# A change to a kernel

A Trainium2 kernel in raw Bass. Each change is traced through the code before it is run; then its result is given, and at the end why.

## The inputs

From the reference program:

~~~python
kernel_name = 'mk_recurrent_d1_jaxref_r4_8a3611'
~~~

The reference program's inputs, by name, type and shape:

~~~text
L0_attn_x: float32 [1, 4096, 256]
L0_attn_time_decay: float32 [256]
L0_attn_time_first: float32 [256]
L0_attn_time_mix_k: float32 [1, 1, 256]
L0_attn_time_mix_v: float32 [1, 1, 256]
L0_attn_time_mix_r: float32 [1, 1, 256]
L0_attn_Wk: float32 [256, 256]
L0_attn_Wv: float32 [256, 256]
L0_attn_Wr: float32 [256, 256]
L0_attn_Wo: float32 [256, 256]
L0_ffn_cn_w1: float32 [256, 256]
L0_ffn_cn_b1: float32 [256]
L0_ffn_cn_w2: float32 [256, 128]
L0_ffn_cn_b2: float32 [128]
L0_ffn_cn_w3: float32 [128, 64]
L0_ffn_cn_b3: float32 [64]
L0_ffn_cn_w4: float32 [64, 1]
L0_ffn_cn_b4: float32 [1]
L0_ffn_gc_w1: float32 [256, 128]
L0_ffn_gc_b1: float32 [128]
L0_ffn_gc_w2: float32 [128, 64]
L0_ffn_gc_b2: float32 [64]
L0_ffn_gc_w3: float32 [64, 1]
L0_ffn_gc_b3: float32 [1]
L0_ffn_adaptive_range: float32 [1]
~~~

## The kernel

This version passes the check below. Parts that the changes do not touch are left out, as marked.

~~~python
from contextlib import ExitStack
import concourse.bass as bass
from concourse import mybir
F32 = mybir.dt.float32
F32R = mybir.dt.float32r
ALU = mybir.AluOpType
ACT = mybir.ActivationFunctionType
AX_X = mybir.AxisListType.X
P = 128
EXP_LN_SET = "natural_log_exp_and_others"
LN_EPS = 1e-5
NEG_INF = -1e38
BASE_COUPLING = 0.1
CYCLES = 3
AHEAD = CYCLES
NET_LAG = (-AHEAD, 0, 1)
MIX_LAG = -1
WKV_LAG = 0
Y_LAG = 1
OUT_LAG = 2
TANH_RING = AHEAD + 1
DECAY, FIRST, MIX, CN_B1, CN_B2, CN_B3, CN_B4, GC_B1, GC_B2, GC_B3, RANGE, SIGN, NVEC = (
    0, 2, 4, 10, 12, 13, 14, 15, 16, 17, 18, 19, 20)
class Slot:
    def __init__(self, tiles, base, reg=None):
        self.tiles, self.base, self.reg = tiles, base, reg
    def live(self, lag):
        return 0 <= self.base - lag < self.tiles
    def count(self, lag, per_tile, k=0):
        const = per_tile * (self.base - lag) + k
        if self.reg is None:
            return max(0, min(const, per_tile * self.tiles))
        assert const > 0
        return self.reg * per_tile + const
    def round(self, chain, per_round, k=0):
        const = per_round * (self.base - max(NET_LAG[chain], 0) + 1) + k
        return const if self.reg is None else self.reg * per_round + const
    def tile(self, lag):
        return self.base - lag if self.reg is None else self.reg + (self.base - lag)
def rwkv_coupled_ffn(nc, x, vec, wk_t, wv_t, wr_t, wo_t, cn_w1, cn_w2, cn_w3, cn_w4, gc_w1, gc_w2, gc_w3, out):
    T, C = x.shape
    M = C // P
    TN = 512
    NT = T // TN
    SUB = TN // P
    D2 = cn_w2.shape[1]
    D3 = cn_w3.shape[1]
    SLOTS = NT + OUT_LAG
    LOOPS = ((OUT_LAG + 1, NT - AHEAD), (NT - AHEAD, NT + MIX_LAG))
# ... lines 50 to 52 left out
    with ExitStack() as ctx:
        def sb(name, *shape):
            return ctx.enter_context(nc.sbuf_tensor(name, [P, *shape], F32))
        def sb_split(name, *shape):
            return [ctx.enter_context(nc.sbuf_tensor(f"{name}_{part}", [P, *shape], F32R))
                    for part in ("high", "low")]
        def sem(name):
            return ctx.enter_context(nc.semaphore(name))
# ... lines 61 to 95 left out
        kv = sb("kv", 2, M, TN)
        r_tanh = sb("r_tanh", M, TN)
        rel = sb("rel", M, TN)
        ex = sb("ex", 4, M, TN)
        STATE_Y, TOKEN_Y, STATE_W, TOKEN_W = range(4)
# ... lines 101 to 115 left out
        o_tanh = sb("o_tanh", SUB, C)
        gate = sb("gate", SUB, C)
        resid = sb("resid", SUB, C)
        w_g1 = y[:, :, 0:D2]
        last_resid = mixed[:, 0, :, :].rearrange("p m t -> p (m t)").rearrange("p (s c) -> p s c", c=C)
        XS = 4
        x_stage = ex[:, :, :, :].rearrange("p a m t -> p a (m t)").rearrange("p a (s c) -> p a s c", c=C)
        xn_stage = kv[:, :, :, :].rearrange("p a m t -> p a (m t)").rearrange("p a (s c) -> p a s c", c=C)
        ps = ctx.enter_context(nc.psum_tensor("ps", [P, 8, TN], F32))
        KVR_BANK = 2 * CYCLES
        GLOBAL_BANK = 2
        def banks_by_token(first):
            return ps[:, first:first + 2, :].rearrange("p b t -> p (b t)").rearrange("p (s c) -> p s c", c=C)
        tok = banks_by_token(KVR_BANK)
# ... lines 130 to 165 left out
        s_relu = sem("output_exponents_done")
# ... lines 167 to 185 left out
        s_g1 = [sem(f"h1_done_{c}") for c in range(CYCLES)]
        s_g2 = [sem(f"h2_done_{c}") for c in range(CYCLES)]
        s_g3 = [sem(f"h3_done_{c}") for c in range(CYCLES)]
        s_th = [sem(f"tanh_done_{c}") for c in range(CYCLES)]
        s_cs = [sem(f"coupling_done_{c}") for c in range(CYCLES)]
        s_mul = [sem(f"turn_done_{c}") for c in range(CYCLES)]
        s_st = [sem(f"state_done_{c}") for c in range(CYCLES)]
        s_tp = sem("out_transposed")
        s_ot = sem("o_tanh_done")
        s_gate = sem("gate_done")
        s_proj = sem("out_projected")
        s_z = sem("gated_done")
        s_xr = sem("residual_loaded")
        s_xl = sem("last_residual_loaded")
        s_add = sem("sum_done")
        s_out = sem("out_stored")
        def last_round(chain, per_round, k):
            assert chain == 1
            return per_round * (NT + 1) + k
        def half_tile(h):
            return slice(h * TN // 2, (h + 1) * TN // 2)
        NET_ORDER = (2, 0, 1)
        def run_slots(eng, slot_body, drain=None):
            for j in range(LOOPS[0][0]):
                slot_body(Slot(NT, j))
            for first, end in LOOPS:
                with eng.Fori(0, end - first) as i:
                    slot_body(Slot(NT, first, i))
            if drain:
                drain(*(Slot(NT, j) for j in range(LOOPS[-1][1], SLOTS)))
            else:
                for j in range(LOOPS[-1][1], SLOTS):
                    slot_body(Slot(NT, j))
        def xt_cols(slot, lag, first=1):
            if slot.reg is None:
                at = (slot.base - lag) * TN + first
                return xt[:, :, at:at + TN]
            return xt[:, :, bass.ds(slot.reg * TN + ((slot.base - lag) * TN + first), TN)]
        def coupling_of(s, lag):
            if s.reg is None:
                return tanh_0[:, s.tile(lag) % TANH_RING, :]
            return tanh_0[:, :, :].rearrange("p r t -> p (r t)")[
                :, bass.ds((s.tile(lag) % TANH_RING) * TN, TN)]
        def is_last(s, lag):
            return s.reg is None and s.tile(lag) == NT - 1
        def wkv_of(s, lag):
            return num if is_last(s, lag) else y
        def reciprocal_of(s):
            return den if is_last(s, Y_LAG) else rec
        def projected_tile(s):
            return banks_by_token(4) if is_last(s, OUT_LAG) else tok
        def turned_tile(s):
            if s.live(NET_LAG[0]):
                return tok
            return banks_by_token(0)
        def prologue_cols(t):
            return xt[:, :, 1 + t * TN:1 + (t + 1) * TN]
        def source(slot, cycle, lag):
            return xt_cols(slot, lag) if cycle == 0 else state[cycle - 1][:, :, :]
        MIX_AFTER = 2
        PROLOGUE_NET = {1: [(0, 0)], 2: [(0, 1)], 3: [(0, 2)], 4: [(1, 0)], 5: [(1, 1)], 6: [(1, 2)],
                        7: [(2, 0), (2, 1), (2, 2)]}
        block = ctx.enter_context(nc.Block())
        @block.sync
        def _(sp):
            def rows(w):
                return w.rearrange("(k p) n -> p k n", p=P)
            def load_x(g):
                if g >= XS:
                    sp.wait_ge(s_xn_v, g - XS + 1)
                    sp.wait_ge(s_xn_s, 2 * (g - XS + 1))
                    sp.wait_ge(s_xn_p, g - XS + 1)
                sp.dma_start(x_stage[:, g % XS, :, :], x_tiles[g]).then_inc(s_x[g % XS], 16)
            def load_w(dst, src, loaded):
                sp.dma_start(dst, src).then_inc(loaded, 16)
            for h in range(2):
                sp.dma_start(x_stage[:, 0, 2 * h:2 * h + 2, :], x_tiles[0, :, 2 * h:2 * h + 2, :]
                             ).then_inc(s_x0[h], 16)
            sp.dma_start(vecs[:, :], vec).then_inc(s_vec, 16)
            load_x(1)
            load_w(w_c1[:, :, :], rows(cn_w1), s_wc)
            load_x(2)
            load_w(w_c2[:, :, :], rows(cn_w2), s_wc)
            load_x(3)
            load_w(w_c3[:, :], cn_w3, s_wc)
            load_w(w_c4[0:D3, :], cn_w4, s_wc)
            load_x(4)
            load_w(w_g1[:, :, :], rows(gc_w1), s_wg)
            load_w(w_g2[:, :], gc_w2, s_wg)
            load_w(w_g3[0:D3, :], gc_w3, s_wg)
            load_x(5)
            for i, w in enumerate((wk_t, wv_t, wr_t)):
                load_w(w_kvr[:, i, :, :], rows(w), s_wt)
            load_x(6)
            load_w(w_o[:, :, :], rows(wo_t), s_wt)
            load_x(7)
            def slot_body(s):
                if s.live(OUT_LAG):
                    sp.wait_ge(s_out, s.count(OUT_LAG, 16))
                    sp.dma_start(resid[:, :, :], x_tiles[s.tile(OUT_LAG)]).then_inc(s_xr, 16)
                    sp.wait_ge(s_add, s.count(OUT_LAG, 1, 1))
                    sp.dma_start(out_tiles[s.tile(OUT_LAG)], resid[:, :, :]).then_inc(s_out, 16)
            def drain(a, b, c):
                slot_body(a)
                sp.wait_ge(s_kvr, 6 * NT)
                sp.dma_start(last_resid, x_tiles[NT - 1]).then_inc(s_xl, 16)
                slot_body(b)
                for h in range(2):
                    sp.wait_ge(s_add, NT + h)
                    sp.dma_start(out_tiles[NT - 1, :, 2 * h:2 * h + 2, :],
                                 last_resid[:, 2 * h:2 * h + 2, :]).then_inc(s_out, 16)
            run_slots(sp, slot_body, drain)
            sp.wait_ge(s_out, 16 * (NT + 1))
        @block.gpsimd
        def _(pool):
            nc.gpsimd.memset(ident[:, :], 0.0).then_inc(s_zero, 1)
            pool.wait_ge(s_zero, 1)
            nc.gpsimd.affine_select(out=ident[:, :], in_=ident[:, :], compare_op=ALU.not_equal, fill=1.0,
                                    base=0, pattern=[[-1, P]], channel_multiplier=1).then_inc(s_ident, 1)
            nc.gpsimd.memset(xt[:, :, 0:1], 0.0).then_inc(s_init, 1)
            nc.gpsimd.memset(opq[:, 0, :, 0:1], NEG_INF).then_inc(s_init, 1)
            nc.gpsimd.memset(opq[:, 1:3, :, 0:1], 0.0).then_inc(s_init, 1)
            pool.wait_ge(s_init, 3)
            nc.gpsimd.memset(power[:, :], -0.5).then_inc(s_power, 1)
            pool.wait_ge(s_power, 1)
            def inverse_std(g):
                pool.wait_ge(s_mv, SUB * (g + 1))
                nc.gpsimd.tensor_scalar(var_eps[:, g, :], meanvar[:, g, :, 1], 1.0, LN_EPS, ALU.mult,
                                        ALU.add).then_inc(s_ve, 1)
                pool.wait_ge(s_ve, g + 1)
                nc.gpsimd.tensor_tensor(rstd[:, g, :], var_eps[:, g, :], power[:, :], ALU.pow).then_inc(s_rstd, 1)
            def difference(s):
                if s.live(MIX_LAG):
                    pool.wait_ge(s_mix, s.count(MIX_LAG, 3 * M))
                    nc.gpsimd.tensor_tensor(diff[:, :, :], xt_cols(s, MIX_LAG), xt_cols(s, MIX_LAG, 0),
                                            ALU.subtract).then_inc(s_diff, 1)
            inverse_std(0)
            for g in range(NT):
                if 1 <= g < NT - 1:
                    inverse_std(g + 1)
                pool.wait_ge(s_shift, g + 1)
                if g >= 2:
                    pool.wait_ge(s_xt, M * (g - 1))
                nc.gpsimd.tensor_scalar(xn_stage[:, g % 2, 1, :], x_stage[:, g % XS, 1, :], rstd[:, g, 1:2],
                                        shift[:, g, 1:2], ALU.mult, ALU.add).then_inc(s_xn_p, 1)
                if g == 0:
                    inverse_std(1)
                if g == MIX_AFTER:
                    pool.wait_ge(s_xe, M)
                    difference(Slot(NT, MIX_LAG))
            pool.wait_ge(s_xe, M * NT)
            def slot_body(s):
                difference(s)
                if s.live(OUT_LAG) and s.live(OUT_LAG - 1):
                    pool.wait_ge(s_xr, s.count(OUT_LAG, 16, 16))
                    pool.wait_ge(s_z, s.count(OUT_LAG, 2, 2))
                    nc.gpsimd.tensor_tensor(resid[:, :, :], gate[:, :, :], resid[:, :, :],
                                            ALU.add).then_inc(s_add, 1)
            run_slots(pool, slot_body)
        @block.scalar
        def _(act):
# ... lines 347 to 349 left out
            def gelu1(c, round_start, chunks=range(M)):
                for m in chunks:
                    act.wait_ge(s_h1[c], round_start(c, M, m + 1))
                    nc.scalar.activation(h1[c][:, m, :], ps[:, 2 * c + m, :], ACT.Gelu,
                                         bias=vecs[:, CN_B1 + m:CN_B1 + m + 1]).then_inc(s_g1[c], 1)
            def gelu2(c, round_start):
                act.wait_ge(s_h2[c], round_start(c, 1, 1))
                nc.scalar.activation(h2[c][:, :], ps[:, 2 * c, :], ACT.Gelu,
                                     bias=vecs[:, CN_B2:CN_B2 + 1]).then_inc(s_g2[c], 1)
            def gelu3(c, round_start):
                act.wait_ge(s_h3[c], round_start(c, 1, 1))
                nc.scalar.activation(h3[c][0:D3, :], ps[0:D3, 2 * c + 1, :], ACT.Gelu,
                                     bias=vecs[0:D3, CN_B3:CN_B3 + 1]).then_inc(s_g3[c], 1)
            def tanh_logit(c, round_start, dst):
                act.wait_ge(s_lg[c], round_start(c, 1, 1))
                nc.scalar.activation(dst, ps[:, 2 * c, :], ACT.Tanh, scale=0.5,
                                     bias=half_b4[:, :]).then_inc(s_th[c], 1)
            def prologue_round(c, per_round, k):
                return k
            def normalise(g):
                act.wait_ge(s_shift, g + 1)
                if g >= 2:
                    act.wait_ge(s_xt, M * (g - 1))
                for k in range(SUB // 2, SUB):
                    nc.scalar.activation(xn_stage[:, g % 2, k, :], x_stage[:, g % XS, k, :], ACT.Identity,
                                         bias=shift[:, g, k:k + 1], scale=rstd[:, g, k:k + 1]
                                         ).then_inc(s_xn_s, 1)
            def store_xt(g):
                for m in range(M):
                    act.wait_ge(s_xt, M * g + m + 1)
                    nc.scalar.activation(xt[:, m, 1 + g * TN:1 + (g + 1) * TN], ps[:, KVR_BANK + m, :],
                                         ACT.Identity, accum_out=tile_sums[:, m, g:g + 1]).then_inc(s_xe, 1)
# ... lines 382 to 389 left out
            def store_k(s, m):
                act.wait_ge(s_kvr, s.count(WKV_LAG, 6, m + 1))
                act.wait_ge(s_rel, s.count(WKV_LAG, 1))
                nc.scalar.copy(kv[:, 0, m, :], ps[:, KVR_BANK + m, :]).then_inc(s_kv, 1)
            act.wait_ge(s_gp, 1)
            nc.scalar.activation(g_h1[:, :], ps[:, GLOBAL_BANK, 0:1], ACT.Gelu,
# ... lines 396 to 408 left out
            for c in range(1, CYCLES):
                act.wait_ge(s_th[c], 1)
            def coupling(s, c):
                lag = max(NET_LAG[c], 0)
                if s.live(lag):
                    if c == 0:
                        act.wait_ge(s_th[0], max(1, s.base - AHEAD + 2) + (0 if s.reg is None else s.reg))
                        factor = coupling_of(s, 0)
                    else:
                        act.wait_ge(s_th[c], s.round(c, 1, 1))
                        factor = coup[c][:, :]
                    nc.scalar.activation(factor, factor, ACT.Identity, scale=beta[:, :],
                                         bias=alpha[:, :]).then_inc(s_cs[c], 1)
            def store_v(s, m):
                if s.live(WKV_LAG):
                    act.wait_ge(s_kvr, s.count(WKV_LAG, 6, M + m + 1))
                    act.wait_ge(s_bv, s.count(WKV_LAG, 1))
                    nc.scalar.copy(kv[:, 1, m, :], ps[:, KVR_BANK + m, :]).then_inc(s_kv, 1)
            def log_den(s):
                if s.live(Y_LAG):
                    act.wait_ge(s_den, s.count(Y_LAG, 1, 1))
                    if not is_last(s, Y_LAG):
                        act.wait_ge(s_y, s.count(Y_LAG, 1))
                    nc.scalar.activation(reciprocal_of(s)[:, :, :], den[:, :, :], ACT.Ln).then_inc(s_ln, 1)
            def reciprocal(s):
                if s.live(Y_LAG):
                    act.wait_ge(s_ln, s.count(Y_LAG, 1, 1))
                    nc.scalar.activation(reciprocal_of(s)[:, :, :], reciprocal_of(s)[:, :, :], ACT.Exp,
                                         scale=-1.0).then_inc(s_rec, 1)
            def output_exponents(s):
                if s.live(WKV_LAG):
                    act.wait_ge(s_rel, s.count(WKV_LAG, 1, 1))
                    for m in range(M):
                        nc.scalar.activation(ex[:, STATE_Y, m, :], rel[:, m, :], ACT.Relu, scale=-1.0,
                                             bias=vecs[:, FIRST + m:FIRST + m + 1]).then_inc(s_relu, 1)
                        nc.scalar.activation(ex[:, TOKEN_Y, m, :], rel[:, m, :], ACT.Relu,
                                             bias=neg_first[:, m:m + 1]).then_inc(s_relu, 1)
            def store_r(s):
                if s.live(WKV_LAG):
                    for m in range(M):
                        act.wait_ge(s_kvr, s.count(WKV_LAG, 6, 2 * M + m + 1))
                        act.wait_ge(s_numr, s.count(WKV_LAG, 1))
                        nc.scalar.copy(r_tanh[:, m, :], ps[:, KVR_BANK + m, :]).then_inc(s_r, 1)
            def exponentials(s):
                if s.live(WKV_LAG):
                    for i, (kind, scale) in enumerate(((STATE_W, 1.0), (TOKEN_W, -1.0))):
                        act.wait_ge(s_arg, s.count(WKV_LAG, 2 * M, M * (i + 1)))
                        nc.scalar.activation(ex[:, kind, :, :], ex[:, kind, :, :], ACT.Exp,
                                             scale=scale).then_inc(s_ex, 1)
                    act.wait_ge(s_relu, s.count(WKV_LAG, 2 * M, 2 * M))
                    nc.scalar.activation(ex[:, 0:2, :, :], ex[:, 0:2, :, :], ACT.Exp, scale=-1.0).then_inc(s_ex, 1)
            def tanh_r(s):
                if s.live(WKV_LAG):
                    act.wait_ge(s_r, s.count(WKV_LAG, M, M))
                    nc.scalar.activation(r_tanh[:, :, :], r_tanh[:, :, :], ACT.Tanh, scale=0.5).then_inc(s_rt, 1)
            def tanh_out(s):
                if s.live(OUT_LAG):
                    for h in range(2):
                        act.wait_ge(s_tp, s.count(OUT_LAG, 2, h + 1))
                        act.wait_ge(s_gate, s.count(OUT_LAG, 2))
                        nc.scalar.activation(o_tanh[:, 2 * h:2 * h + 2, :], turned_tile(s)[:, 2 * h:2 * h + 2, :],
                                             ACT.Tanh, scale=0.5).then_inc(s_ot, 1)
            def exp_session(s):
                if s.live(WKV_LAG) or s.live(Y_LAG):
                    nc.scalar.preload_act_table_set(EXP_LN_SET)
                    store_v(s, 0)
                    log_den(s)
                    store_v(s, 1)
                    reciprocal(s)
                    output_exponents(s)
                    store_r(s)
                    exponentials(s)
                    nc.scalar.preload_act_table(ACT.Gelu)
            def slot_body(s):
                nets = [c for c in NET_ORDER if s.live(NET_LAG[c])]
                if s.base > 0:
                    for m in range(M):
                        store_k(s, m)
                coupling(s, 0)
                exp_session(s)
                for c in (2, 0):
                    if c in nets:
                        gelu1(c, s.round)
                tanh_out(s)
                if 1 in nets:
                    gelu1(1, s.round)
                tanh_r(s)
                for layer in (gelu2, gelu3):
                    for c in nets:
                        layer(c, s.round)
                for c in nets:
                    if c == 0:
                        act.wait_ge(s_mul[0], s.count(0, 1))
                    elif s.live(c):
                        act.wait_ge(s_mul[c], s.count(c, 1, 1))
                    tanh_logit(c, s.round, coup[c][:, :] if c else coupling_of(s, NET_LAG[0]))
                for c in (2, 1):
                    coupling(s, c)
            def drain(a, b, c):
# ... lines 508 to 514 left out
                tanh_out(a)
                gelu3(1, a.round)
                gelu2(2, a.round)
                act.wait_ge(s_mul[1], NT - 1)
                tanh_logit(1, a.round, coup[1][:, :])
                coupling(a, 1)
                gelu3(2, a.round)
                exp_session(b)
                gelu1(1, last_round, (0,))
                tanh_r(a)
                act.wait_ge(s_mul[2], NT - 2)
                tanh_logit(2, a.round, coup[2][:, :])
                gelu1(1, last_round, (1,))
                coupling(a, 2)
                gelu2(1, last_round)
                tanh_out(b)
                gelu3(1, last_round)
                act.wait_ge(s_mul[1], NT)
                tanh_logit(1, last_round, coup[1][:, :])
                for h in range(2):
                    act.wait_ge(s_th[1], last_round(1, 1, 1))
                    act.wait_ge(s_mul[2], NT - 1)
                    nc.scalar.activation(coup[2][:, half_tile(h)], coup[1][:, half_tile(h)], ACT.Identity,
                                         scale=beta[:, :], bias=alpha[:, :]).then_inc(s_cs[2], 1)
                tanh_out(c)
            run_slots(act, slot_body, drain)
        @block.vector
        def _(dve):
            V = nc.vector
            dve.wait_ge(s_vec, 16)
            V.tensor_scalar(neg_first[:, :], vecs[:, FIRST:FIRST + M], -1.0, None, ALU.mult).then_inc(s_const, 1)
            V.tensor_scalar(half_b4[:, :], vecs[:, CN_B4:CN_B4 + 1], 0.5, None, ALU.mult).then_inc(s_const, 1)
            V.tensor_scalar(half_g3[:, :], vecs[:, GC_B3:GC_B3 + 1], 0.5, None, ALU.mult).then_inc(s_const, 1)
            V.tensor_tensor(range_sign[:, :], vecs[:, RANGE:RANGE + 1], vecs[:, SIGN:SIGN + 1],
                            ALU.mult).then_inc(s_const, 1)
            V.tensor_scalar(base_sign[:, :], vecs[:, SIGN:SIGN + 1], BASE_COUPLING, None,
                            ALU.mult).then_inc(s_const, 1)
            dve.wait_ge(s_const, 4)
            V.tensor_scalar(beta[:, :], range_sign[:, :], 0.3, None, ALU.mult).then_inc(s_const, 1)
            dve.wait_ge(s_decay, 1)
            V.tensor_scalar(decay[:, :], decay_pos[:, :], -1.0, None, ALU.mult).then_inc(s_const, 1)
            def tile_stats(g):
                if g:
# ... lines 558 to 565 left out
            def tile_shift(g):
                dve.wait_ge(s_rstd, g + 1)
                V.scalar_tensor_tensor(out=shift[:, g, :], in0=meanvar[:, g, :, 0], scalar=-1.0,
                                       in1=rstd[:, g, :], op0=ALU.mult, op1=ALU.mult).then_inc(s_shift, 1)
            def mix(s, projections=range(3)):
                if s.live(MIX_LAG):
                    prev = xt_cols(s, MIX_LAG, 0)
                    dve.wait_ge(s_diff, s.count(MIX_LAG, 1, 1))
                    for w in projections:
                        dve.wait_ge(s_kvr, max(0, s.count(MIX_LAG, 6, 2 * w - 4)) if s.reg is None else
                                    s.count(MIX_LAG, 6, 2 * w - 4))
                        for m in range(M):
# ... lines 578 to 581 left out
            def split(parts, whole, waits=()):
                V.tensor_copy(parts[0], whole).then_inc(s_split, 1)
                for wait in waits:
                    dve.wait_ge(*wait)
                V.tensor_tensor(parts[1], whole, parts[0].bitcast(F32), ALU.subtract).then_inc(s_split, 1)
            def split_xt(s):
                if s.live(NET_LAG[0]):
                    dve.wait_ge(s_h1[0], s.round(0, M))
                    split([part[:, :, :] for part in xt_split], xt_cols(s, NET_LAG[0]),
                          [(s_split, s.round(0, 2, 1))])
# ... lines 592 to 594 left out
            for g in range(NT):
# ... lines 596 to 601 left out
                V.tensor_scalar(xn_stage[:, g % 2, 0, :], x_stage[:, g % XS, 0, :], meanvar[:, g, 0, 0:1],
                                rstd[:, g, 0:1], ALU.subtract, ALU.mult).then_inc(s_xn_v, 1)
                if g == MIX_AFTER + 4:
                    dve.wait_ge(s_wc, 16 * 4)
# ... lines 606 to 608 left out
            dve.wait_ge(s_wt, 16 * 4)
            V.tensor_scalar(w_o[:, :, :], w_o[:, :, :], 0.25, None, ALU.mult).then_inc(s_const, 1)
            dve.wait_ge(s_xe, M * NT)
            V.tensor_reduce(ctx_sum[:, :], tile_sums[:, :, :], AX_X, ALU.add).then_inc(s_sum, 1)
            dve.wait_ge(s_sum, 1)
            V.tensor_scalar(ctx_mean[:, :], ctx_sum[:, :], 1.0 / T, None, ALU.mult).then_inc(s_mean, 1)
            dve.wait_ge(s_ga, 3)
            V.tensor_tensor(alpha[:, :], range_sign[:, :], g_tanh[:, :], ALU.mult).then_inc(s_alpha, 1)
            dve.wait_ge(s_alpha, 1)
            V.scalar_tensor_tensor(out=alpha[:, :], in0=alpha[:, :], scalar=0.7, in1=base_sign[:, :],
                                   op0=ALU.mult, op1=ALU.add).then_inc(s_alpha, 1)
            def update(s, c):
                lag = c
                if s.live(lag):
                    src = source(s, c, lag)
                    dst = h1[0] if c == 1 and s.reg is None and s.tile(lag) == NT - 1 else state[c]
                    dve.wait_ge(s_cs[c], s.count(lag, 1, 1))
                    if c:
                        dve.wait_ge(s_st[c - 1], s.count(lag, M, M))
                    if c == 0 and s.live(OUT_LAG):
                        dve.wait_ge(s_st[2], s.count(OUT_LAG, M, M))
                    tu = turned[c % 2]
                    factor = coup[c][:, :] if c else coupling_of(s, 0)
                    V.tensor_tensor(tu[:, :, :], factor.unsqueeze(1).to_broadcast([P, M, TN]), src,
                                    ALU.mult).then_inc(s_mul[c], 1)
                    dve.wait_ge(s_mul[c], s.count(lag, 1, 1))
                    if dst is h1[0]:
                        dve.wait_ge(s_h2[0], NT - AHEAD + 1)
                    elif c + 1 < CYCLES:
                        dve.wait_ge(s_h1[c + 1], s.count(lag, M, M))
                        if s.live(lag + 1):
                            dve.wait_ge(s_st[c + 1], s.count(lag + 1, M, M))
                    else:
                        dve.wait_ge(s_tp, s.count(lag, 2))
                    V.tensor_tensor(dst[:, 0, :], src[:, 0, :], tu[:, 1, :], ALU.add).then_inc(s_st[c], 1)
                    V.tensor_tensor(dst[:, 1, :], src[:, 1, :], tu[:, 0, :], ALU.subtract).then_inc(s_st[c], 1)
            O, PN, Q = 0, 1, 2
            def maxima(s):
                if s.live(WKV_LAG):
                    for m in range(M):
                        dve.wait_ge(s_kv, s.count(WKV_LAG, 2 * M, m + 1))
                        dve.wait_ge(s_carry, s.count(WKV_LAG, 1))
                        V.tensor_tensor_scan(opq[:, O, m, 1:1 + TN], decay[:, m:m + 1].to_broadcast([P, TN]),
                                             kv[:, 0, m, :], opq[:, O, m, 0:1], ALU.add, ALU.max).then_inc(s_o, 1)
            def exponents(s):
                if s.live(WKV_LAG):
                    dve.wait_ge(s_o, s.count(WKV_LAG, M, M))
                    dve.wait_ge(s_relu, s.count(WKV_LAG, 2 * M))
                    V.tensor_tensor(rel[:, :, :], opq[:, O, :, 0:TN], kv[:, 0, :, :],
                                    ALU.subtract).then_inc(s_rel, 1)
                    dve.wait_ge(s_rel, s.count(WKV_LAG, 1, 1))
                    for kind, op in ((STATE_W, ALU.min), (TOKEN_W, ALU.max)):
                        for m in range(M):
                            V.tensor_scalar(ex[:, kind, m, :], rel[:, m, :], decay[:, m:m + 1], 0.0, ALU.add,
                                            op).then_inc(s_arg, 1)
            def recurrences(s):
                if s.live(WKV_LAG):
                    dve.wait_ge(s_ex, s.count(WKV_LAG, 3, 2))
                    dve.wait_ge(s_st[0], s.count(0, M, M))
                    dve.wait_ge(s_kv, s.count(WKV_LAG, 2 * M, 2 * M))
                    V.tensor_tensor(b2v[:, :, :], ex[:, TOKEN_W, :, :], kv[:, 1, :, :], ALU.mult).then_inc(s_b2v, 1)
                    for m in range(M):
                        V.tensor_tensor_scan(opq[:, Q, m, 1:1 + TN], ex[:, STATE_W, m, :], ex[:, TOKEN_W, m, :],
                                             opq[:, Q, m, 0:1], ALU.mult, ALU.add).then_inc(s_q, 1)
                    dve.wait_ge(s_b2v, s.count(WKV_LAG, 1, 1))
                    for m in range(M):
                        V.tensor_tensor_scan(opq[:, PN, m, 1:1 + TN], ex[:, STATE_W, m, :], b2v[:, m, :],
                                             opq[:, PN, m, 0:1], ALU.mult, ALU.add).then_inc(s_p, 1)
            def gate_state(s, halves=range(2)):
                if s.live(OUT_LAG):
                    dve.wait_ge(s_add, s.count(OUT_LAG, 1))
                    for h in halves:
                        dve.wait_ge(s_ot, s.count(OUT_LAG, 2, h + 1))
                        V.scalar_tensor_tensor(out=gate[:, 2 * h:2 * h + 2, :], in0=o_tanh[:, 2 * h:2 * h + 2, :],
                                               scalar=1.0, in1=turned_tile(s)[:, 2 * h:2 * h + 2, :], op0=ALU.add,
                                               op1=ALU.mult).then_inc(s_gate, 1)
            def denominator(s):
                if s.live(WKV_LAG):
                    dve.wait_ge(s_ex, s.count(WKV_LAG, 3, 3))
                    dve.wait_ge(s_q, s.count(WKV_LAG, M, M))
                    dve.wait_ge(s_ln, s.count(WKV_LAG, 1))
                    V.tensor_tensor(den[:, :, :], ex[:, STATE_Y, :, :], opq[:, Q, :, 0:TN],
                                    ALU.mult).then_inc(s_aq, 1)
                    dve.wait_ge(s_p, s.count(WKV_LAG, M, M))
                    dve.wait_ge(s_numr, s.count(WKV_LAG, 1))
                    V.tensor_tensor(num[:, :, :], ex[:, STATE_Y, :, :], opq[:, PN, :, 0:TN],
                                    ALU.mult).then_inc(s_ap, 1)
                    dve.wait_ge(s_aq, s.count(WKV_LAG, 1, 1))
                    V.tensor_tensor(den[:, :, :], ex[:, TOKEN_Y, :, :], den[:, :, :], ALU.add).then_inc(s_den, 1)
            def numerator(s):
                if s.live(WKV_LAG):
                    V.tensor_tensor(b2v[:, :, :], ex[:, TOKEN_Y, :, :], kv[:, 1, :, :], ALU.mult).then_inc(s_bv, 1)
                    dve.wait_ge(s_ap, s.count(WKV_LAG, 1, 1))
                    V.tensor_copy(opq[:, :, :, 0:1], opq[:, :, :, TN:TN + 1]).then_inc(s_carry, 1)
                    dve.wait_ge(s_bv, s.count(WKV_LAG, 1, 1))
                    V.tensor_tensor(num[:, :, :], num[:, :, :], b2v[:, :, :], ALU.add).then_inc(s_num, 1)
            def wkv_output(s):
                if s.live(Y_LAG):
                    dve.wait_ge(s_rec, s.count(Y_LAG, 1, 1))
                    dve.wait_ge(s_numr, s.count(Y_LAG, 1, 1))
                    if not is_last(s, Y_LAG):
                        dve.wait_ge(s_proj, s.count(Y_LAG, 2))
                    V.tensor_tensor(wkv_of(s, Y_LAG)[:, :, :], num_r[:, :, :],
                                    reciprocal_of(s)[:, :, :], ALU.mult).then_inc(s_y, 1)
            def times_r(s):
                if s.live(WKV_LAG):
                    dve.wait_ge(s_num, s.count(WKV_LAG, 1, 1))
                    dve.wait_ge(s_rt, s.count(WKV_LAG, 1, 1))
                    if s.live(Y_LAG):
                        dve.wait_ge(s_y, s.count(Y_LAG, 1, 1))
                    V.scalar_tensor_tensor(out=num_r[:, :, :], in0=r_tanh[:, :, :], scalar=1.0, in1=num[:, :, :],
                                           op0=ALU.add, op1=ALU.mult).then_inc(s_numr, 1)
            def gated(s, h):
                if s.live(OUT_LAG):
                    dve.wait_ge(s_gate, s.count(OUT_LAG, 2, h + 1))
                    dve.wait_ge(s_proj, s.count(OUT_LAG, 2, h + 1))
                    V.tensor_tensor(gate[:, 2 * h:2 * h + 2, :], projected_tile(s)[:, 2 * h:2 * h + 2, :],
                                    gate[:, 2 * h:2 * h + 2, :], ALU.mult).then_inc(s_z, 1)
            def slot_body(s):
                update(s, 2)
                update(s, 1)
                maxima(s)
                exponents(s)
                split_xt(s)
                update(s, 0)
                mix(s)
                recurrences(s)
                gate_state(s)
                denominator(s)
                if s.live(NET_LAG[0]):
                    numerator(s)
                    wkv_output(s)
                    for h in range(2):
                        gated(s, h)
                else:
                    for h in range(2):
                        gated(s, h)
                    wkv_output(s)
                    numerator(s)
                times_r(s)
            def drain(a, b, c):
# ... lines 750 to 752 left out
                exponents(a)
                update(a, 0)
                recurrences(a)
                denominator(a)
                gate_state(a)
                update(b, 1)
                wkv_output(a)
                for h in range(2):
                    gated(a, h)
                numerator(a)
                times_r(a)
                update(b, 2)
                wkv_output(b)
                gate_state(b)
                for h in range(2):
                    gated(b, h)
                for h in range(2):
                    half = half_tile(h)
                    dve.wait_ge(s_cs[2], NT + h)
                    dve.wait_ge(s_st[1], M * NT)
                    V.tensor_tensor(turned[0][:, :, half], coup[2][:, half].unsqueeze(1).to_broadcast(
                        [P, M, TN // 2]), h1[0][:, :, half], ALU.mult).then_inc(s_mul[2], 1)
                    dve.wait_ge(s_mul[2], NT + h)
                    dve.wait_ge(s_tp, 2 * (NT - 1))
                    V.tensor_tensor(state[2][:, 0, half], h1[0][:, 0, half], turned[0][:, 1, half],
                                    ALU.add).then_inc(s_st[2], 1)
                    V.tensor_tensor(state[2][:, 1, half], h1[0][:, 1, half], turned[0][:, 0, half],
                                    ALU.subtract).then_inc(s_st[2], 1)
                dve.wait_ge(s_xl, 16)
                gate_state(c, (0,))
                gated(c, 0)
                gate_state(c, (1,))
                gated(c, 1)
                for h in range(2):
                    dve.wait_ge(s_z, 2 * (NT - 1) + h + 1)
                    V.tensor_tensor(last_resid[:, 2 * h:2 * h + 2, :], gate[:, 2 * h:2 * h + 2, :],
                                    last_resid[:, 2 * h:2 * h + 2, :], ALU.add).then_inc(s_add, 1)
            run_slots(dve, slot_body, drain)
        @block.tensor
        def _(pe):
            mm = nc.tensor.matmul
            pe.wait_ge(s_ident, 1)
            def layer1(c, round_start, src, ready=None):
                if ready:
                    pe.wait_ge(*ready)
                pe.wait_ge(s_th[c], round_start(c, 1, 0))
                for m in range(M):
                    for k in range(M):
                        last = mm(ps[:, 2 * c + m, :], w_c1[:, k, m * P:(m + 1) * P], src[:, k, :],
                                  start=(k == 0), stop=(k == M - 1))
                    last.then_inc(s_h1[c], 1)
            def layer1_split(c, round_start, splits):
                pe.wait_ge(s_split, splits)
                pe.wait_ge(s_th[c], round_start(c, 1, 0))
                products = [(k, w, x) for w, x in ((1, 0), (0, 1), (0, 0)) for k in range(M)]
                for m in range(M):
                    for i, (k, w, x) in enumerate(products):
                        last = mm(ps[:, 2 * c + m, :], w_c1_split[w][:, k, m * P:(m + 1) * P],
                                  xt_split[x][:, k, :], start=(i == 0), stop=(i == len(products) - 1))
                    last.then_inc(s_h1[c], 1)
            def layer2(c, round_start):
                pe.wait_ge(s_g1[c], round_start(c, M, M))
                for k in range(M):
                    last = mm(ps[:, 2 * c, :], w_c2[:, k, :], h1[c][:, k, :], start=(k == 0), stop=(k == M - 1))
                last.then_inc(s_h2[c], 1)
            def layer3(c, round_start):
                pe.wait_ge(s_g2[c], round_start(c, 1, 1))
                mm(ps[0:D3, 2 * c + 1, :], w_c3[:, :], h2[c][:, :], start=True, stop=True).then_inc(s_h3[c], 1)
            def logits(c, round_start):
                pe.wait_ge(s_g3[c], round_start(c, 1, 1))
                mm(ps[:, 2 * c, :], w_c4[0:D3, :], h3[c][0:D3, :], start=True, stop=True).then_inc(s_lg[c], 1)
            def prologue_round(c, per_round, k):
                return k
            def prologue_net(step):
                for layer, t in PROLOGUE_NET.get(step, ()):
                    if layer == 0:
                        layer1(t, prologue_round, prologue_cols(t), (s_xe, M * (t + 1)))
                    else:
                        (layer2, layer3)[layer - 1](t, prologue_round)
# ... lines 832 to 845 left out
            def project(s, w, m):
                pe.wait_ge(s_mix, s.count(WKV_LAG, 3 * M, M * (w + 1)))
                if w == 0:
                    pe.wait_ge(s_z, s.count(OUT_LAG, 2))
                else:
                    pe.wait_ge(s_kv, s.count(WKV_LAG, 2 * M, M * (w - 1) + m + 1))
                for k in range(M):
                    last = mm(ps[:, KVR_BANK + m, :], w_kvr[:, w, k, m * P:(m + 1) * P],
                              mixed[:, w, k, :], start=(k == 0), stop=(k == M - 1))
                last.then_inc(s_kvr, 1)
            pe.wait_ge(s_wg, 16 * 3)
            pe.wait_ge(s_wt, 16 * 4)
            pe.wait_ge(s_xe, M * NT)
            logits(0, prologue_round)
            pe.wait_ge(s_mean, 1)
            for m in range(M):
                last = mm(ps[:, GLOBAL_BANK, 0:1], w_g1[:, m, :], ctx_mean[:, m:m + 1], start=(m == 0),
                          stop=(m == 1))
            last.then_inc(s_gp, 1)
            logits(2, prologue_round)
            pe.wait_ge(s_ga, 1)
            mm(ps[0:D3, GLOBAL_BANK, 1:2], w_g2[:, :], g_h1[:, :], start=True, stop=True).then_inc(s_gp, 1)
            project(Slot(NT, 0), 0, 0)
            pe.wait_ge(s_ga, 2)
            mm(ps[:, GLOBAL_BANK, 2:3], w_g3[0:D3, :], g_h2[0:D3, :], start=True, stop=True).then_inc(s_gp, 1)
            project(Slot(NT, 0), 0, 1)
            pe.wait_ge(s_ga, 3)
            logits(1, prologue_round)
            pe.wait_ge(s_const, 8)
            def turn_state(s):
                if s.live(OUT_LAG):
                    last_tile = s.reg is None and s.tile(OUT_LAG) == NT - 1
                    pe.wait_ge(s_st[2], s.count(OUT_LAG, M, M))
                    if not s.live(NET_LAG[0]):
                        pe.wait_ge(s_th[0], NT - AHEAD + 1)
                    for h in range(2):
                        if s.live(NET_LAG[0]):
                            pe.wait_ge(s_r, s.count(WKV_LAG, M, h + 1))
                            pe.wait_ge(s_z, s.count(OUT_LAG, 2))
                        if last_tile and h:
                            pe.wait_ge(s_st[2], M * (NT + 1))
                        pe.wait_ge(s_gate, s.count(OUT_LAG, 2))
                        for k in (2 * h, 2 * h + 1):
                            for m in range(M):
                                last = nc.tensor.transpose(turned_tile(s)[:, k, m * P:(m + 1) * P],
                                                           state[2][:, m, k * P:(k + 1) * P], ident[:, :])
                        last.then_inc(s_tp, 1)
            def project_out(s, h, parts=range(2)):
                if s.live(OUT_LAG):
                    src, dst = wkv_of(s, OUT_LAG), projected_tile(s)
                    pe.wait_ge(s_y, s.count(OUT_LAG, 1, 1))
                    if is_last(s, OUT_LAG):
                        pe.wait_ge(s_th[2], NT)
                    elif s.live(NET_LAG[0]):
                        pe.wait_ge(s_gate, s.count(OUT_LAG, 2, h + 1))
                    else:
                        pe.wait_ge(s_r, s.count(WKV_LAG, M, h + 1))
                        pe.wait_ge(s_z, s.count(OUT_LAG, 2))
                    for k in [2 * h + part for part in parts]:
                        for m in range(M):
                            last = mm(dst[:, k, :], src[:, m, k * P:(k + 1) * P], w_o[:, m, :],
                                      start=(m == 0), stop=(m == M - 1))
                    if 1 in parts:
                        last.then_inc(s_proj, 1)
            def slot_body(s):
                nets = [c for c in NET_ORDER if s.live(NET_LAG[c])]
                if s.live(WKV_LAG):
                    for w in range(3):
                        for m in range(M):
                            if s.base > 0 or w > 0:
                                project(s, w, m)
                if 2 in nets:
                    layer1(2, s.round, state[1], (s_st[1], s.count(1, M, M)))
                if 0 in nets:
                    layer1_split(0, s.round, s.round(0, 2, 2))
                turn_state(s)
                if 1 in nets:
                    layer1(1, s.round, state[0], (s_st[0], s.count(0, M, M)))
                if not s.live(NET_LAG[0]):
                    project_out(s, 0)
                    project_out(s, 1)
                for c in nets:
                    layer2(c, s.round)
                if s.live(NET_LAG[0]):
                    project_out(s, 0)
                    project_out(s, 1)
                for layer in (layer3, logits):
                    for c in nets:
                        layer(c, s.round)
            def drain(a, b, c):
# ... lines 936 to 938 left out
                layer1(2, a.round, state[1], (s_st[1], a.count(1, M, M)))
                turn_state(a)
                layer1(1, a.round, state[0], (s_st[0], a.count(0, M, M)))
                project_out(a, 0)
                layer2(1, a.round)
                project_out(a, 1, (0,))
                layer3(1, a.round)
                layer2(2, a.round)
                logits(1, a.round)
                project_out(a, 1, (1,))
                layer3(2, a.round)
                logits(2, a.round)
                layer1(1, last_round, h1[0], (s_st[1], M * NT))
                project_out(b, 0)
                layer2(1, last_round)
                project_out(b, 1)
                turn_state(b)
                layer3(1, last_round)
                project_out(c, 0)
                logits(1, last_round)
                project_out(c, 1)
                turn_state(c)
            run_slots(pe, slot_body, drain)
def kernel(**inputs):
    import numpy as np
    import concourse.bacc as bacc
    from concourse import mybir as _mybir
    from concourse.bass_utils import run_bass_kernel_spmd as run
    a = {k: np.asarray(v) for k, v in inputs.items()}
    x = a["L0_attn_x"]
    T, C = x.shape[1:]
    def chunks(v):
        return np.ascontiguousarray(v.reshape(-1, P).T)
    vec = np.zeros((P, NVEC), np.float32)
    vec[:, DECAY:DECAY + 2] = chunks(a["L0_attn_time_decay"])
    vec[:, FIRST:FIRST + 2] = chunks(a["L0_attn_time_first"])
    for i, n in enumerate("kvr"):
        vec[:, MIX + 2 * i:MIX + 2 * i + 2] = chunks(a[f"L0_attn_time_mix_{n}"])
    vec[:, CN_B1:CN_B1 + 2] = chunks(a["L0_ffn_cn_b1"])
    vec[:, CN_B2] = a["L0_ffn_cn_b2"]
    vec[0:64, CN_B3] = a["L0_ffn_cn_b3"]
    vec[:, CN_B4] = a["L0_ffn_cn_b4"]
    vec[:, GC_B1] = a["L0_ffn_gc_b1"]
    vec[0:64, GC_B2] = a["L0_ffn_gc_b2"]
    vec[:, GC_B3] = a["L0_ffn_gc_b3"]
    vec[:, RANGE] = a["L0_ffn_adaptive_range"]
    vec[0:64, SIGN] = 1.0
    vec[64:P, SIGN] = -1.0
    arrays = {
        "x": x.reshape(T, C), "vec": vec,
        "wk_t": a["L0_attn_Wk"].T, "wv_t": a["L0_attn_Wv"].T, "wr_t": a["L0_attn_Wr"].T, "wo_t": a["L0_attn_Wo"].T,
        "cn_w1": a["L0_ffn_cn_w1"], "cn_w2": a["L0_ffn_cn_w2"], "cn_w3": a["L0_ffn_cn_w3"],
        "cn_w4": np.repeat(a["L0_ffn_cn_w4"], P, axis=1),
        "gc_w1": a["L0_ffn_gc_w1"], "gc_w2": a["L0_ffn_gc_w2"],
        "gc_w3": np.repeat(a["L0_ffn_gc_w3"], P, axis=1),
    }
    arrays = {k: np.ascontiguousarray(v) for k, v in arrays.items()}
    nc = bacc.Bacc("TRN2", target_bir_lowering=False, num_devices=1)
    args = [nc.dram_tensor(k, v.shape, _mybir.dt.from_np(v.dtype), kind="ExternalInput").ap()
            for k, v in arrays.items()]
    out = nc.dram_tensor("out", (T, C), F32, kind="ExternalOutput").ap()
    rwkv_coupled_ffn(nc, *args, out)
    r = run(nc, [arrays], core_ids=[0])
    return r.results[0]["out"].reshape(1, T, C)
~~~

## The check

Each version is built for the chip and then run in the instruction-level simulator with its race detector on. The run must end, and the outputs must be finite and agree with the reference within bounds. A version can fail by a data race, a semaphore race, a deadlock, NaN or inf, wrong values, a read of memory that it has not written, or a refusal by the build. The simulator fills memory that was never written with NaN and refuses most reads of bytes that still belong to an earlier tile.

## Change 1, to the kernel above

~~~diff
--- before.py
+++ after.py
@@ -232,9 +232,19 @@
             return num if is_last(s, lag) else y
         def reciprocal_of(s):
             return den if is_last(s, Y_LAG) else rec
+        def tokens_of(buffer, last_buffer, s):
+            if is_last(s, OUT_LAG):
+                return last_buffer.rearrange("p m t -> p (m t)").rearrange("p (s c) -> p s c", c=C)
+            return buffer
+        def o_tanh_of(s):
+            return tokens_of(o_tanh, kv[:, 0, :, :], s)
+        def gate_of(s):
+            return tokens_of(gate, rel[:, :, :], s)
         def projected_tile(s):
             return banks_by_token(4) if is_last(s, OUT_LAG) else tok
         def turned_tile(s):
+            if is_last(s, OUT_LAG):
+                return banks_by_token(2)
             if s.live(NET_LAG[0]):
                 return tok
             return banks_by_token(0)
@@ -465,8 +475,9 @@
                 if s.live(OUT_LAG):
                     for h in range(2):
                         act.wait_ge(s_tp, s.count(OUT_LAG, 2, h + 1))
-                        act.wait_ge(s_gate, s.count(OUT_LAG, 2))
-                        nc.scalar.activation(o_tanh[:, 2 * h:2 * h + 2, :], turned_tile(s)[:, 2 * h:2 * h + 2, :],
+                        if not is_last(s, OUT_LAG):
+                            act.wait_ge(s_gate, s.count(OUT_LAG, 2))
+                        nc.scalar.activation(o_tanh_of(s)[:, 2 * h:2 * h + 2, :], turned_tile(s)[:, 2 * h:2 * h + 2, :],
                                              ACT.Tanh, scale=0.5).then_inc(s_ot, 1)
             def exp_session(s):
                 if s.live(WKV_LAG) or s.live(Y_LAG):
@@ -527,8 +538,8 @@
                 gelu1(1, last_round, (1,))
                 coupling(a, 2)
                 gelu2(1, last_round)
+                gelu3(1, last_round)
                 tanh_out(b)
-                gelu3(1, last_round)
                 act.wait_ge(s_mul[1], NT)
                 tanh_logit(1, last_round, coup[1][:, :])
                 for h in range(2):
@@ -676,10 +687,13 @@
                                              opq[:, PN, m, 0:1], ALU.mult, ALU.add).then_inc(s_p, 1)
             def gate_state(s, halves=range(2)):
                 if s.live(OUT_LAG):
-                    dve.wait_ge(s_add, s.count(OUT_LAG, 1))
+                    if is_last(s, OUT_LAG):
+                        dve.wait_ge(s_relu, 2 * M * NT)
+                    else:
+                        dve.wait_ge(s_add, s.count(OUT_LAG, 1))
                     for h in halves:
                         dve.wait_ge(s_ot, s.count(OUT_LAG, 2, h + 1))
-                        V.scalar_tensor_tensor(out=gate[:, 2 * h:2 * h + 2, :], in0=o_tanh[:, 2 * h:2 * h + 2, :],
+                        V.scalar_tensor_tensor(out=gate_of(s)[:, 2 * h:2 * h + 2, :], in0=o_tanh_of(s)[:, 2 * h:2 * h + 2, :],
                                                scalar=1.0, in1=turned_tile(s)[:, 2 * h:2 * h + 2, :], op0=ALU.add,
                                                op1=ALU.mult).then_inc(s_gate, 1)
             def denominator(s):
@@ -722,8 +736,8 @@
                 if s.live(OUT_LAG):
                     dve.wait_ge(s_gate, s.count(OUT_LAG, 2, h + 1))
                     dve.wait_ge(s_proj, s.count(OUT_LAG, 2, h + 1))
-                    V.tensor_tensor(gate[:, 2 * h:2 * h + 2, :], projected_tile(s)[:, 2 * h:2 * h + 2, :],
-                                    gate[:, 2 * h:2 * h + 2, :], ALU.mult).then_inc(s_z, 1)
+                    V.tensor_tensor(gate_of(s)[:, 2 * h:2 * h + 2, :], projected_tile(s)[:, 2 * h:2 * h + 2, :],
+                                    gate_of(s)[:, 2 * h:2 * h + 2, :], ALU.mult).then_inc(s_z, 1)
             def slot_body(s):
                 update(s, 2)
                 update(s, 1)
@@ -765,8 +779,6 @@
                 wkv_output(b)
                 gate_state(b)
                 for h in range(2):
-                    gated(b, h)
-                for h in range(2):
                     half = half_tile(h)
                     dve.wait_ge(s_cs[2], NT + h)
                     dve.wait_ge(s_st[1], M * NT)
@@ -778,6 +790,8 @@
                                     ALU.add).then_inc(s_st[2], 1)
                     V.tensor_tensor(state[2][:, 1, half], h1[0][:, 1, half], turned[0][:, 0, half],
                                     ALU.subtract).then_inc(s_st[2], 1)
+                for h in range(2):
+                    gated(b, h)
                 dve.wait_ge(s_xl, 16)
                 gate_state(c, (0,))
                 gated(c, 0)
@@ -785,7 +799,7 @@
                 gated(c, 1)
                 for h in range(2):
                     dve.wait_ge(s_z, 2 * (NT - 1) + h + 1)
-                    V.tensor_tensor(last_resid[:, 2 * h:2 * h + 2, :], gate[:, 2 * h:2 * h + 2, :],
+                    V.tensor_tensor(last_resid[:, 2 * h:2 * h + 2, :], gate_of(c)[:, 2 * h:2 * h + 2, :],
                                     last_resid[:, 2 * h:2 * h + 2, :], ALU.add).then_inc(s_add, 1)
             run_slots(dve, slot_body, drain)
         @block.tensor
@@ -872,19 +886,21 @@
             pe.wait_ge(s_ga, 3)
             logits(1, prologue_round)
             pe.wait_ge(s_const, 8)
-            def turn_state(s):
+            def turn_state(s, halves=range(2)):
                 if s.live(OUT_LAG):
-                    last_tile = s.reg is None and s.tile(OUT_LAG) == NT - 1
                     pe.wait_ge(s_st[2], s.count(OUT_LAG, M, M))
-                    if not s.live(NET_LAG[0]):
+                    if is_last(s, OUT_LAG):
+                        pe.wait_ge(s_th[1], last_round(1, 1, 1))
+                    elif not s.live(NET_LAG[0]):
                         pe.wait_ge(s_th[0], NT - AHEAD + 1)
-                    for h in range(2):
+                    for h in halves:
                         if s.live(NET_LAG[0]):
                             pe.wait_ge(s_r, s.count(WKV_LAG, M, h + 1))
                             pe.wait_ge(s_z, s.count(OUT_LAG, 2))
-                        if last_tile and h:
+                        if not is_last(s, OUT_LAG):
+                            pe.wait_ge(s_gate, s.count(OUT_LAG, 2))
+                        elif h:
                             pe.wait_ge(s_st[2], M * (NT + 1))
-                        pe.wait_ge(s_gate, s.count(OUT_LAG, 2))
                         for k in (2 * h, 2 * h + 1):
                             for m in range(M):
                                 last = nc.tensor.transpose(turned_tile(s)[:, k, m * P:(m + 1) * P],
@@ -951,13 +967,15 @@
                 layer1(1, last_round, h1[0], (s_st[1], M * NT))
                 project_out(b, 0)
                 layer2(1, last_round)
-                project_out(b, 1)
+                project_out(b, 1, (0,))
+                layer3(1, last_round)
                 turn_state(b)
-                layer3(1, last_round)
+                logits(1, last_round)
+                project_out(b, 1, (1,))
                 project_out(c, 0)
-                logits(1, last_round)
+                turn_state(c, (0,))
                 project_out(c, 1)
-                turn_state(c)
+                turn_state(c, (1,))
             run_slots(pe, slot_body, drain)
 def kernel(**inputs):
     import numpy as np
~~~

### Trace

1. Hunks, in the diff's order.
- `tokens_of`, `o_tanh_of`, `gate_of`: for the last tile, the tanh goes to `kv[:, 0]` and the gate to `rel`. `turned_tile` puts the last tile in banks 2 and 3.
- ACT `tanh_out`: destination `o_tanh_of(s)`; the `s_gate` wait is dropped for the last tile.
- ACT drain: `gelu3(1, last_round)` moves ahead of `tanh_out(b)`.
- DVE `gate_state`: for the last tile, `s_add` is replaced by `s_relu >= 2 * M * NT`; operands go through `gate_of` and `o_tanh_of`.
- DVE `gated`: operands go through `gate_of(s)`.
- DVE drain: `gated(b, h)` moves after the half-tile state updates; the final add reads `gate_of(c)`.
- PE `turn_state`: takes `halves`; for the last tile it waits on `s_th[1]` instead of `s_th[0]`, and drops `s_gate`.
- PE drain: `project_out(b, 1)` is split, `layer3` and `logits` move earlier, and `turn_state(c)` is split around `project_out(c, 1)`.

2. Drain slots. `range(LOOPS[-1][1], SLOTS)` is NT-1, NT, NT+1, so a, b, c output tiles NT-3, NT-2, NT-1. M is 2, as C is two chunks of 128; `is_last(s, OUT_LAG)` holds only for c.

3. Shapes. `kv[:, 0]` and `rel` each hold 2 x 512 floats per partition, which is 4 x 256, the shape of `o_tanh` and `gate`. All are SBUF, legal for ACT and DVE. `banks_by_token(2)` is banks 2 and 3, with tokens k=0,1 in bank 2 and k=2,3 in bank 3.

4. Are banks 2 and 3 free when PE transposes c? They are chain 1's. The last reader is `tanh_logit(1, last_round, ...)`, reading bank 2. Its increment takes `s_th[1]` to `last_round(1,1,1)` = NT+2: the prologue gives 1, slots 0 to NT-1 give NT, and this one gives 1 more. `pe.wait_ge(s_th[1], last_round(1, 1, 1))` demands exactly that. Bank 3's last reader, `gelu3`, is covered by the `s_g3` wait inside `logits`. Closed.

5. Bank sharing afterwards. ACT reads bank 2 after `s_tp` while PE writes bank 3 for h=1; the DVE reads bank 2 after `s_ot`, when ACT may be in bank 3. `project_out(c, ...)` writes banks 4 and 5. The PSUM page forbids two engines on one bank and quadrant together, and these pairs use different banks or follow a semaphore.

6. `project_out(b, 1, (0,))` then `(1,)`. Each k runs its two matmuls, start then stop, without interruption, so the second start in bank 7 clears only bits of a finished group. The increment comes with part 1, giving `s_proj` = 2(NT-1). Sound.

7. Deadlock in the new orders? ACT `gelu3(1, last_round)` waits on PE `layer3`, which needs `s_g2[1]` from the earlier ACT `gelu2`. PE `turn_state(b)` needs `s_st[2]` from `update(b, 2)`, whose factor comes from `coupling(a, 2)`, earlier on ACT. ACT `tanh_out(b)` then gets `s_tp`; `tanh_logit` gets `logits`, which PE issues after `turn_state(b)`. The DVE `gate_state(b)` gets `s_ot`, then the half updates get `s_cs[2]` = NT and NT+1. `gated(b, h)` needs `project_out(b, 1, (1,))`, which PE reaches without waiting on it. PE's first turn of c needs `s_st[2] >= M * NT` from half 0; the second needs M(NT+1). No cycle.

8. State halves after the move. The write to `state[2]` still follows `dve.wait_ge(s_tp, 2 * (NT - 1))`, so b's transposes are done. Overwriting `turned[0]` still follows `gate_state(b)`, whose `s_ot` wait lies behind `turn_state(b)`'s `s_st[2]` wait, so `update(b, 2)`'s reads had completed.

9. Is `kv[:, 0]` free for ACT `tanh_out(c)`? Its last reader is the `exponents` subtraction of tile NT-1, and the scans precede that through `s_o`. ACT waited `s_rel` >= NT in `output_exponents` for that tile, before its table work for slot b. `store_k` is on ACT itself, and the scans wait for it through `s_kv`. The placement of `exp_session(a)` is in the left-out drain lines, but `log_den(b)` in any case waits for `s_den` = NT, which lies behind ACT's `s_ex` for that tile. Closed.

10. Is `rel` free for `gate_state(c)`? ACT's Relu reads number 4 per tile, and `2 * M * NT` is all of them. The DVE's own reads increment `s_arg`; ACT waits for 2M of these per tile before `s_ex`, and `recurrences(a)` waits for `s_ex`. Ordered.

11. Which orders left with `dve.wait_ge(s_add, s.count(OUT_LAG, 1))`? For c it was `s_add >= NT-1`. It protected `gate` from being overwritten while Pool reads it for tile NT-2; that use is gone, since c writes `rel`. But `s_add` has two incrementers: Pool's `resid` add for tiles up to NT-2 (the condition `s.live(OUT_LAG - 1)` excludes c), and the DVE's two final adds.

12. Values. Pool's add for tile NT-2 should bring `s_add` from NT-2 to NT-1. SP in `slot_body(b)` waits `s_add >= s.count(OUT_LAG, 1, 1)` = NT-1 and then stores `resid`. The DVE's final adds should bring NT and NT+1, awaited by `sp.wait_ge(s_add, NT + h)`.

13. Does another wait hold the DVE's first final add behind Pool's add of b? Ahead of it come `s_xl`, `s_relu`, `s_ot`, `s_gate`, `s_proj` and `s_z >= 2(NT-1)+1`. `s_z` and `s_gate` come from the DVE itself, `s_relu` and `s_ot` from ACT, `s_proj` from PE. `s_xl` is the load into `last_resid`, issued before `slot_body(b)` and waiting only on `s_kvr`. PE's turn of c no longer waits on `s_gate`, and that would not have involved Pool anyway. None comes from Pool's final add.

14. Pool's add needs `s_xr` for tile NT-2, a DMA that itself follows the store of tile NT-3 through `s_out`, and `s_z >= 2(NT-1)`. The DVE goes on after its `gated(b, 1)` with no such wait. The DVE may therefore increment `s_add` from NT-2 to NT-1 first. SP's wait for NT-1 is then met by the wrong increment, and `resid` would be stored while Pool has not added. Likewise, Pool's increment could help satisfy NT+h before the matching half is written. In `last_resid` and `resid` this would become a data race too, but its root is the wait that different increments can meet.

15. Remaining place: Pool reads `gate` of b after `s_z`, and no later write to `gate` exists. That side closes.

16. Weighing. PSUM, buffers and queue orders close. The one fault is the shared counter `s_add`: the removed wait ordered Pool's increment before the DVE's, and nothing replaces it. It is missing on every schedule as an ordering, whereas wrong data depends on timing. The forecast is a semaphore race on `s_add` at the drain's end.

Verdict before the run: it fails with a semaphore race (chance of passing: 6 in 100).

### Result

The version failed with a semaphore race.

~~~text
SemaphoreRace: SP (I-144) waits for semaphore $196 sum_done >= 7, which can be met by Pool (I-311) (incremented it to 7) and also by DVE (I-1922) (incremented it to 8): on hardware the wait may pass after either.
~~~

## Trying a fix

Steps 11 to 14 found this. With NT = 8, SP's wait for `sum_done` >= 7 is `slot_body(b)`'s; 7 is Pool's add, 8 the DVE's first final add. The DVE must again wait for Pool's count, and only immediately before its own two increments.

~~~diff
--- before.py
+++ after.py
@@ -798,4 +798,5 @@
                 gate_state(c, (1,))
                 gated(c, 1)
+                dve.wait_ge(s_add, NT - 1)
                 for h in range(2):
                     dve.wait_ge(s_z, 2 * (NT - 1) + h + 1)
~~~

The wait for 7 puts both DVE increments after Pool's, so they can only be 8 and 9, as SP's last waits expect. Pool needs `s_z` >= 14, given by `gated(b, 1)` before the new wait, and a load that waits on earlier stores only, so no cycle forms. The early gate of the last tile stays. The remaining risk is a second fault in the reused `kv`, `rel` or banks 2 and 3, whose orders close on the printed lines. Chance of passing: 93 in 100.

The patched version passed the check.

The pass confirms that one DVE wait removes the reported race and leaves no deadlock or other fault that the check finds; the patched version was not run on a chip. It cures the fault. It gives up the overlap of the DVE's final adds with Pool's last add. The forecast's load "that waits on earlier stores only" is false: SP also passes `sp.wait_ge(s_kvr, 6 * NT)` and `slot_body(a)`'s `s_add` wait first.

## Why change 1 failed

For a wait for at least a count, where every increment is 1, an increment that it did not count must be ordered after the wait or after the increments that it counted. Before the change, `dve.wait_ge(s_add, s.count(OUT_LAG, 1))` in `gate_state(c)` supplied the second order.

A chip could be harmed (not run): engines synchronise only through semaphores, as the Trainium skill's architecture page states. SP could store `resid` before Pool adds `gate` to it.

The trace in hindsight. The forecast before the first run was right, for the reported cause: steps 11 and 13 hold in what decides the case, the two incrementers and the absence of any wait on Pool's final add.

Step 14 is false where it says Pool's increment "could help satisfy NT+h before the matching half is written", and so in its data race on `last_resid`. From 6, the waits for 8 and 9 need two and all three of the remaining increments, and the DVE's two come in order. Any two include half 0, so only `resid` is exposed.

Step 13's load "waiting only on `s_kvr`" is also false: SP issues it after `slot_body(a)`, which waits for `s_add >= NT-2`. Nor is it true that the `s_gate` wait "would not have involved Pool": the count comes from `gate_state(b)`, which waits for Pool's `s_add` >= NT-2. Neither orders Pool's last add.

Step 9 partly leaned on left-out drain lines, but `s_den` closes it in print.

To carry over. When a wait is removed because its buffer moved, check whether the same wait also ordered increments of that semaphore by two engines; if so, and nothing else orders them, a lower threshold on the shared count may be met by the wrong one.
